# A change to a kernel

A Trainium2 kernel in Tile. Each change is traced through the code before it is run; then its result is given, and at the end why.

## The inputs

From the reference program:

~~~python
kernel_name = 'mk_gps_d1_gnn_r16_1fc262'
~~~

The reference program's inputs, by name, type and shape:

~~~text
x: float32 [3125, 256]
src: int32 [100000]
dst: int32 [100000]
L0_gnn_theta_w: float32 [256, 256]
L0_gnn_theta_b: float32 [256]
L0_gnn_phi_w: float32 [256, 256]
L0_gnn_phi_b: float32 [256]
L0_mix_w_qkv: float32 [1536, 256]
L0_mix_w_out: float32 [256, 512]
L0_mix_b_out: float32 [256]
L0_ffn_Wr: float32 [256, 8]
L0_ffn_br: float32 [8]
L0_ffn_ln_g: float32 [8, 256]
L0_ffn_ln_b: float32 [8, 256]
L0_ffn_W1: float32 [8, 256, 1024]
L0_ffn_b1: float32 [8, 1024]
L0_ffn_W2: float32 [8, 1024, 256]
L0_ffn_b2: float32 [8, 256]
~~~

## The kernel

This version passes the check below. Parts that the changes do not touch are left out, as marked.

~~~python
from contextlib import ExitStack
import concourse.bass as bass
import concourse.tile as tile
from concourse import mybir
from concourse._compat import with_exitstack
from concourse.masks import make_identity
F32 = mybir.dt.float32
BF16 = mybir.dt.bfloat16
I32 = mybir.dt.int32
I16 = mybir.dt.int16
U32 = mybir.dt.uint32
AF = mybir.ActivationFunctionType
OP = mybir.AluOpType
AX = mybir.AxisListType
PSUM = bass.MemoryType.PSUM
DRAM = bass.MemoryType.DRAM
P = 128
N = 3125
NT = 25
NP = NT * P
TAIL = N - (NT - 1) * P
D = 256
NE = 100000
T = 782
EP = P * T
HEADS, DH = 8, 64
INNER = HEADS * DH
E = 8
H = 1024
FC = H // P
SM = 4 + FC
EPS = 1e-5
NEG = -1.0e38
GROUPS = ((12, 25), (6, 12), (1, 6), (0, 1))
STEPS = (240, 161, 228, 153)
CAPS = (512, 256, 256)
G = len(GROUPS)
COL = [sum(STEPS[:g]) for g in range(G + 1)]
W = 8
WN = 5
LAG, STORED, PER_MIX = 6, 4, 6
PER_TILE = (5, 7, 4)
TICK = 1.25
ROWS = 256
KEYS = 391
KR = EP // KEYS
DUMP = NP
MAGIC = 1597463007.0
@with_exitstack
def gps_layer(ctx: ExitStack, tc: tile.TileContext, x, src, dst, thetaT, phiT, gbias, wq, wkvT,
              woT, bout, wr, br, small, w12, b2, out):
    nc = tc.nc
    keep = ctx.enter_context(tc.tile_pool(name="keep", bufs=1))
    dram = ctx.enter_context(tc.tile_pool(name="dram", bufs=1, space=DRAM))
    clock = {"now": 0.0, "edges": 0, "tasks": 0, "pe": 0.0}
    def on_pe(us):
        clock["pe"] = max(clock["pe"], clock["now"]) + us / TICK
    def row_index(ap):
        return bass.IndirectOffsetOnAxis(ap=ap, axis=0)
    issued = []
    ahead = []
    def behind(now):
        for a in now:
            for b in ahead:
                tc.add_manual_dep(a.ins, b.ins.name, mybir.DependencyInfo(
                    mybir.DependencyClass.NoSync, mybir.DependencyReason.DATA), reason="issue order")
        ahead[:] = now
        issued.extend(now)
    moved = []
    def move(queue, to, of):
        now = queue.dma_start(to, of)
        if moved:
            tc.add_manual_dep(now.ins, moved[-1].ins.name, mybir.DependencyInfo(
                mybir.DependencyClass.NoSync, mybir.DependencyReason.DATA), reason="issue order")
        moved[:] = [now]
    def gather(to, table, index):
        got = nc.gpsimd.indirect_dma_start(out=to, out_offset=None, in_=table, in_offset=row_index(index))
        behind([got])
    def scatter(*rows):
        put = []
        for table, index, of in rows:
            put.append(nc.gpsimd.indirect_dma_start(out=table, out_offset=row_index(index), in_=of, in_offset=None))
            for b in put[:-1]:
                tc.declare_no_dep(put[-1].ins, b.ins, reason="distinct rows")
        behind(put)
    b_d = dram.tile([NP, D], F32, name="b_d")
    s_d = dram.tile([EP + 1, D], F32, name="s_d")
    xs_d = [dram.tile([E * cap + 2 * P * (GROUPS[g][1] - GROUPS[g][0]), D], F32, name=f"xs_d{g}")
            for g, cap in enumerate(CAPS)]
    ys_d = [dram.tile([E * cap + 1, D], F32, name=f"ys_d{g}") for g, cap in enumerate(CAPS)]
    ident = keep.tile([P, P], F32, name="ident")
    make_identity(nc, ident)
    win = ExitStack()
    wide = win.enter_context(tc.tile_pool(name="win", bufs=WN))
    mm = win.enter_context(tc.tile_pool(name="mm", bufs=2, space=PSUM))
    early = ExitStack()
    ea = early.enter_context(tc.tile_pool(name="early", bufs=1))
    apart = keep.tile([P, P], F32, name="apart")
    nc.gpsimd.iota(apart, pattern=[[1, P]], base=0, channel_multiplier=-1, allow_small_or_imprecise_dtypes=True)
    before = keep.tile([P, P], F32, name="before")
    nc.vector.tensor_scalar(before, apart, 0.0, None, op0=OP.is_gt)
    def to_next(pool, apart):
        one_more = pool.tile([P, P], F32, name="one_more")
        nc.vector.tensor_scalar(one_more, apart, -1.0, None, op0=OP.is_equal)
        wraps = pool.tile([P, P], F32, name="wraps")
        nc.vector.tensor_scalar(wraps, apart, float(P - 1), None, op0=OP.is_equal)
        return one_more, wraps
    following = to_next(ea, apart)
    one_less = ea.tile([P, P], F32, name="one_less")
    nc.vector.tensor_scalar(one_less, apart, 1.0, None, op0=OP.is_equal)
    wraps_b = ea.tile([P, P], F32, name="wraps_b")
    nc.vector.tensor_scalar(wraps_b, apart, float(1 - P), None, op0=OP.is_equal)
    ones = keep.tile([P, P], F32, name="ones")
    nc.vector.memset(ones, 1.0)
    count = keep.tile([P, E], F32, name="count")
    nc.gpsimd.iota(count, pattern=[[1, E]], base=0, channel_multiplier=0, allow_small_or_imprecise_dtypes=True)
    one_h = keep.tile([P, 1], BF16, name="one_h")
    nc.vector.memset(one_h, 1.0)
    node = keep.tile([P, NT], F32, name="node")
    nc.gpsimd.iota(node, pattern=[[P, NT]], base=0, channel_multiplier=1, allow_small_or_imprecise_dtypes=True)
    lane = node[:, 0:1]
    eps = keep.tile([P, 1], F32, name="eps")
    nc.vector.memset(eps, EPS)
    real = keep.tile([P, 1], F32, name="real")
    nc.vector.tensor_scalar(real, lane, float(TAIL), None, op0=OP.is_lt)
    dstI = ea.tile([P, T], I32, name="dstI")
    srcI = keep.tile([P, T], I32, name="srcI")
    cut = keep.tile([P, T], F32, name="cut")
    x_sb = keep.tile([P, NT, D], F32, name="x_sb")
    SPLIT = GROUPS[0][0]
    xn_lo = keep.tile([P, SPLIT, D], F32, name="xn_lo")
    xn_hi = keep.tile([P, NT - SPLIT, D], F32, name="xn_hi")
    def xn2(i):
        return xn_lo[:, i, :] if i < SPLIT else xn_hi[:, i - SPLIT, :]
    def xnT(i, c=None):
        rows = xn2(i).rearrange("p (c k) -> p c k", c=2)
        return rows if c is None else rows[:, c, :]
    end_i = keep.tile([P, NT], I32, name="end_i")
    to_node = keep.tile([P, G, NT], F32, name="to_node")
    through = keep.tile([P, G, P], BF16, name="through")
    am_w = keep.tile([P, 2, 2 * D], F32, name="am_w")
    bias = keep.tile([1, 2 * D], F32, name="bias")
    wr_sb = keep.tile([P, 2, E], F32, name="wr_sb")
    br_sb = keep.tile([1, E], F32, name="br_sb")
    b2_sb = keep.tile([E, D], F32, name="b2_sb")
    sm = keep.tile([P, SM, E], F32, name="sm")
    table = keep.tile([P, 1], F32, name="table")
    bad = keep.tile([P, 2 * G - 1], F32, name="bad")
    share = keep.tile([P, 2, NT], F32, name="share")
    slot_i = keep.tile([P, 2, NT], I32, name="slot_i")
    from_i = keep.tile([P, 2, NT], I32, name="from_i")
    full = keep.tile([P, E], F32, name="full")
    nc.vector.memset(bad, 0.0)
    def rows_of(of, g):
        return of[P * COL[g]:P * COL[g + 1]].rearrange("(p t) -> p t", t=STEPS[g])
    x_rows = x[0:(NT - 1) * P].rearrange("(i p) d -> p i d", p=P)
    def load_x():
        nc.vector.memset(x_sb[:, NT - 1, :], 0.0)
        for i0 in range(0, NT - 1, 6):
            move(nc.sync, x_sb[:, i0:i0 + 6, :], x_rows[:, i0:i0 + 6, :])
        move(nc.sync, x_sb[0:TAIL, NT - 1, :], x[(NT - 1) * P:N])
    def moments(pool, of, n):
        st = pool.tile([P, nc.vector.BN_STATS_DIM], F32, name=f"st{n}")
        nc.vector.bn_stats(st, of)
        mv = pool.tile([P, nc.vector.BN_AGGR_DIM], F32, name=f"mv{n}")
        nc.vector.bn_aggr(mv, st)
        return mv[:, 0:1], mv[:, 1:2]
    def normalize(to, of, mean, rs):
        nc.vector.tensor_scalar(to, of, mean, rs, op0=OP.subtract, op1=OP.mult)
    def norm_stages(work, ps, i, wb=None, b_rows=None, held=None):
        mean, var = moments(work, x_sb[:, i, :], 0)
        rs = work.tile([P, 1], F32, name="rs")
# ... lines 173 to 175 left out
        xn = work.tile([P, D], F32, name="xn")
        normalize(xn, x_sb[:, i, :], mean, rs)
        tr = ps.tile([P, 2, P], F32, name="tr")
# ... lines 179 to 183 left out
        if wb is not None:
            bp = ps.tile([P, D], F32, name="bp")
# ... lines 186 to 188 left out
            if i % 5 == 0:
                held["bt"] = work.tile([P, 5, D], F32, name="bt", bufs=2)
            nc.scalar.copy(held["bt"][:, i % 5, :], bp)
            if i % 5 == 4:
                move(nc.sync, b_rows[:, i - 4:i + 1, :], held["bt"])
    def skewed(pieces, stages, also):
        pieces = list(pieces)
        for k in range(len(pieces) + max(ago for _, ago in stages)):
            for stage, ago in stages:
                if 0 <= k - ago < len(pieces):
                    next(pieces[k - ago], None)
            if k in also:
                also[k]()
    def search(pool, work, ps, flat):
        table = flat.rearrange("(r t) -> r t", t=KEYS)
        ends = work.tile([P, 2], I32, name="ends")
        with nc.allow_non_contiguous_dma(reason="one edge of each run"):
            for k in range(2):
                move(nc.sync, ends[:, k:k + 1], table[k * P:(k + 1) * P, KEYS - 1:KEYS])
        ends_f = work.tile([P, 2], F32, name="ends_f")
        nc.vector.tensor_copy(ends_f, ends)
        row = work.tile([P, NP], I16, name="row")
        nc.gpsimd.iota(row, pattern=[[1, NP]], base=0, channel_multiplier=0)
        past_p = ps.tile([P, NT, 2], F32, name="past_p")
        for k in range(2):
            past = work.tile([P, NP], BF16, name="past")
# ... lines 215 to 217 left out
        run = pool.tile([P, NT], F32, name="run")
        nc.vector.tensor_reduce(run, past_p, AX.X, OP.add)
        keys = {}
        def fetch():
            run_i = pool.tile([P, NT], I32, name="run_i")
            nc.vector.tensor_copy(run_i, run)
            for i in reversed(range(NT)):
                keys[i] = pool.tile([P, KEYS], I32, name=f"keys{i}")
                gather(keys[i], table, run_i[:, i:i + 1])
        return run, keys, fetch
    def places(pool, ps, run, keys, bound, following):
        upto = pool.tile([P, NT + 1], F32, name="upto")
        nc.vector.memset(upto[:, NT:NT + 1], 0.0)
        for i in reversed(range(NT)):
            hit = pool.tile([P, KEYS], BF16, name="hit", bufs=2)
# ... lines 233 to 236 left out
        next_p = ps.tile([P, NT], F32, name="mm")
# ... lines 238 to 240 left out
        has = pool.tile([P, NT], F32, name="has")
# ... lines 242 to 245 left out
    def borders(pool, ps, firsts, lasts, ok, following):
        n = len(firsts)
        fl = pool.tile([P, 2, n + 1], F32, name="fl")
        for g in range(n):
# ... lines 250 to 253 left out
        next_p = ps.tile([P, n], F32, name="mm")
# ... lines 255 to 257 left out
        to = pool.tile([P, n], F32, name="to")
        nc.vector.tensor_tensor(to, fl[:, 1, 0:n], next_p, OP.not_equal)
        nc.vector.tensor_scalar(to, to, ok, None, op0=OP.mult)
        valid = pool.tile([P, n], F32, name="valid")
        nc.vector.tensor_scalar(valid, fl[:, 1, 0:n], 0.0, None, op0=OP.is_ge)
        nc.vector.tensor_tensor(to, to, valid, OP.mult)
        dump = pool.tile([P, 1], F32, name="dump")
# ... lines 265 to 270 left out
        new = pool.tile([P, P], F32, name="new")
        rows = pool.tile([P, 2, P], F32, name="rows")
        for g in range(n):
            rows_p = ps.tile([P, 2, P], F32, name="mm")
# ... lines 275 to 277 left out
            if g == 0:
                nc.vector.memset(new[:, 0:1], 1.0)
            else:
                nc.vector.tensor_tensor(new[:, 0:1], rows_p[:, 0, 0:1], rows[:, 1, P - 1:P], OP.not_equal)
            rows = pool.tile([P, 2, P], F32, name="rows")
# ... lines 283 to 287 left out
    def cuts(dstI, lo, hi):
        nc.vector.tensor_tensor(cut[:, lo + 1:hi], dstI[:, lo + 1:hi], dstI[:, lo:hi - 1], OP.not_equal)
        nc.vector.tensor_scalar(cut[:, lo + 1:hi], cut[:, lo + 1:hi], NEG, None, op0=OP.mult)
    def fold(g, j, t, last):
        if last is not None:
            nc.vector.scalar_tensor_tensor(g[:, j, :], last, cut[:, t:t + 1], g[:, j, :], op0=OP.add, op1=OP.max)
        return g[:, j, :]
    def carry(pool, ps, g, last, chain, carried):
        lt_p = ps.tile([P, 2, P], F32, name="mm")
# ... lines 297 to 300 left out
        st = pool.tile([P, 2, P], F32, name="ct", bufs=2)
        for c in range(2):
            nc.vector.tensor_tensor_scan(st[:, c, :], through[:, g, :], lt_p[:, c, :],
                                         chain[0][:, c, P - 1:P] if chain else 0.0, op0=OP.add, op1=OP.max)
        chain[:] = [st]
        yield 2
        cr_p = ps.tile([P, D], F32, name="mm")
# ... lines 308 to 311 left out
        cr = pool.tile([P, D + 1], F32, name=f"cr{g}", bufs=1)
# ... lines 313 to 315 left out
    def last_rows(work, i, table):
        r1 = work.tile([P, D], F32, name="r1", bufs=4)
        gather(r1, table, end_i[:, i:i + 1])
        return r1
    def without_edges(ps, i):
        am = ps.tile([P, 2 * D], F32, name="mm")
        nc.tensor.matmul(am, ones[0:1, :], bias, start=True, stop=False)
        for c in range(2):
            nc.tensor.matmul(am, xnT(i, c), am_w[:, c, :], start=False, stop=False)
        nc.tensor.matmul(am[:, D:2 * D], ident, x_sb[:, i, :], start=False, stop=True)
        on_pe(3.1)
        yield 3
        nc.scalar.copy(xn2(i), am[:, 0:D])
        nc.scalar.copy(x_sb[:, i, :], am[:, D:2 * D])
    def roots(work, v):
        y = work.tile([P, 2], F32, name="root")
        nc.vector.tensor_scalar(y.bitcast(I32), v.bitcast(I32), -0.5, MAGIC, op0=OP.mult, op1=OP.add)
        nc.vector.tensor_scalar(v, v, -0.5, None, op0=OP.mult)
        for _ in range(3):
            t = work.tile([P, 2], F32, name="root_t")
            nc.vector.tensor_mul(t, y, y)
            nc.vector.tensor_mul(t, t, v)
            nc.vector.scalar_tensor_tensor(y, t, 1.5, y, op0=OP.add, op1=OP.mult)
        return y
    def token_tile(work, ps, i, r1, slices, carried, top, top_i, newton=False, then=None):
        xi = x_sb[:, i, :]
        at_once = then is not None
        def after(ticks):
            return min(ticks, 1) if at_once else ticks
        picks = []
        for g in slices:
            picks.append(work.tile([P, P], F32, name="oh", bufs=G))
            nc.vector.tensor_scalar(picks[-1], apart, to_node[:, g, i:i + 1], None, op0=OP.is_equal)
        yield after(3)
        while slices[-1] not in carried:
            yield 1
        r2 = ps.tile([P, D + 1], F32, name="am")
        for k, g in enumerate(slices):
            nc.tensor.matmul(r2, picks[k], carried[g], start=(k == 0), stop=(k == len(slices) - 1))
        on_pe(0.65 * len(slices))
        yield after(3)
        none = work.tile([P, 1], F32, name="none")
# ... lines 358 to 364 left out
        rs = work.tile([P, 2], F32, name="rs1")
# ... lines 366 to 368 left out
        if newton:
            rs = roots(work, rs)
            yield 1
        else:
            nc.scalar.activation(rs, rs, AF.Sqrt)
            yield after(4)
            nc.vector.reciprocal(rs, rs)
        off = work.tile([P, 1], F32, name="off")
        nc.vector.scalar_tensor_tensor(off, mean, -1.0, rs[:, 0:1], op0=OP.mult, op1=OP.mult)
        xt = work.tile([P, D], F32, name="xt")
        nc.scalar.activation(xt, xi, AF.Identity, bias=off, scale=rs[:, 0:1])
        if then:
            nc.scalar.activation(table, eps, AF.Gelu)
            both = work.tile([P, 1], F32, name="both")
            nc.vector.tensor_mul(both, rs[:, 0:1], rs[:, 1:2])
            normalize(xn2(i), xi, mean, both)
            then()
        else:
            nc.scalar.activation(xn2(i), xt, AF.Copy, scale=rs[:, 1:2])
        yield after(3)
        tr = ps.tile([P, 2, P], F32, name="mm")
# ... lines 390 to 393 left out
        xtT = work.tile([P, 2, P], F32, name="xtT", bufs=1)
        nc.scalar.copy(xtT, tr)
        yield after(2)
        lg = ps.tile([P, E], F32, name="mm")
        nc.tensor.matmul(lg, ones[0:1, :], br_sb, start=True, stop=False)
        for c in range(2):
            nc.tensor.matmul(lg, xtT[:, c, :], wr_sb[:, c, :], start=False, stop=(c == 1))
        on_pe(0.5)
        yield after(4)
        nc.vector.max(top, lg)
        nc.vector.max_index(top_i, top, lg)
    def shares(ro, i0, i1, top, top_i, made):
        nt = i1 - i0
        s0, s1 = share[:, 0, i0:i1], share[:, 1, i0:i1]
        nc.vector.tensor_sub(s1, top[:, :, 0], top[:, :, 1])
        nc.scalar.activation(s1, s1, AF.Tanh, scale=0.5)
        which = ro.tile([P, nt, 2], F32, name="which")
        nc.vector.tensor_copy(which, top_i[:, :, 0:2])
        pick = ro.tile([P, 2, nt, E], F32, name="pick")
        for k in range(2):
            nc.vector.tensor_tensor(pick[:, k], which[:, :, k:k + 1].to_broadcast([P, nt, E]),
                                    count[:, None, :].to_broadcast([P, nt, E]), OP.is_equal)
        made.append(pick)
        yield 3
        nc.vector.tensor_scalar(s0, s1, 0.5, 0.5, op0=OP.mult, op1=OP.add)
        nc.vector.tensor_scalar(s1, s1, -0.5, 0.5, op0=OP.mult, op1=OP.add)
    def slots(ro, ps, g, half, i0, i1, pick, taken):
        first, cap = GROUPS[g][0], CAPS[g]
        of_group = (GROUPS[g][1] - first) * P
        nt = i1 - i0
        took = ro.tile([P, nt, E], F32, name="took")
        nc.vector.tensor_add(took, pick[:, 0], pick[:, 1])
        if i1 == NT:
            nc.vector.tensor_scalar(took[:, nt - 1, :], took[:, nt - 1, :], real, None, op0=OP.mult)
        cnt_p = ps.tile([P, 2, nt, E], F32, name="mm")
        nc.tensor.matmul(cnt_p[:, 0], before, took, start=True, stop=True)
        nc.tensor.matmul(cnt_p[:, 1], ones, took, start=True, stop=True)
        goes_on = ro.tile([P, E, nt], F32, name="goes_on")
        nc.vector.memset(goes_on, 1.0)
        nc.vector.memset(goes_on[:, :, 0:1], 0.0)
        yield 3
        tot = ro.tile([P, E, nt], F32, name="tot")
        nc.vector.tensor_copy(tot, cnt_p[:, 1].rearrange("p i e -> p e i"))
        upto = ro.tile([P, E, nt], F32, name="upto_e")
        if taken:
            nc.vector.tensor_copy(upto[:, :, 0], tot[:, :, 0])
            nc.vector.tensor_add(tot[:, :, 0], tot[:, :, 0], taken[-1])
        all_in = ro.tile([P, E, nt], F32, name=f"all_in{half}")
        nc.vector.tensor_tensor_scan(all_in.rearrange("p e i -> p (e i)"), goes_on.rearrange("p e i -> p (e i)"),
                                     tot.rearrange("p e i -> p (e i)"), 0.0, op0=OP.mult, op1=OP.add)
        if taken:
            nc.vector.tensor_copy(tot[:, :, 0], upto[:, :, 0])
        taken.append(all_in[:, :, nt - 1])
        nc.vector.tensor_sub(upto, all_in, tot)
        rank = ro.tile([P, nt, E], F32, name="rank")
        nc.vector.tensor_tensor(rank, cnt_p[:, 0], upto.rearrange("p e i -> p i e"), OP.add)
        over = ro.tile([P, nt, E], F32, name="over")
        nc.vector.tensor_scalar(over, rank, float(cap), None, op0=OP.is_ge)
        lost = ro.tile([P, nt, E], F32, name="lost")
        nc.vector.tensor_tensor(lost, over, took, OP.mult)
        nc.vector.tensor_reduce(bad[:, 1 + 2 * g + half:2 + 2 * g + half], lost.rearrange("p i e -> p (i e)"), AX.X, OP.add)
        yield 1
        base = ro.tile([P, E], F32, name="base")
        nc.vector.tensor_scalar(base, count, float(cap), None, op0=OP.mult)
        nc.vector.tensor_tensor(rank, rank, base[:, None, :].to_broadcast([P, nt, E]), OP.add)
        dump = ro.tile([P, nt], F32, name="dump2")
        nc.vector.tensor_scalar(dump, node[:, i0:i1], float(E * cap - first * P), None, op0=OP.add)
        away = ro.tile([P, nt, E], F32, name="away")
        nc.vector.tensor_tensor(away, dump[:, :, None].to_broadcast([P, nt, E]), rank, OP.subtract)
        nc.vector.tensor_tensor(away, away, over, OP.mult)
        nc.vector.tensor_tensor(rank, rank, away, OP.add)
        yield 1
        mine = ro.tile([P, 2, nt, E], F32, name="mine")
        nc.vector.tensor_tensor(mine, pick, rank[:, None, :, :].to_broadcast([P, 2, nt, E]), OP.mult)
        slot_f = ro.tile([P, 2, nt], F32, name="slot_f")
        nc.vector.tensor_reduce(slot_f, mine, AX.X, OP.add)
        nc.vector.tensor_scalar(from_i[:, :, i0:i1], slot_f, float(E * cap), None, op0=OP.min)
        out2 = ro.tile([P, nt], F32, name="out2")
        nc.vector.tensor_scalar(out2, slot_f[:, 1, :], float(E * cap), float(of_group), op0=OP.is_ge, op1=OP.mult)
        nc.vector.tensor_tensor(slot_f[:, 1, :], slot_f[:, 1, :], out2, OP.add)
        nc.vector.tensor_copy(slot_i[:, :, i0:i1], slot_f)
    def rows_in(i):
        return P if i < NT - 1 else TAIL
    HALF = FC * D
    def first_of(w):
        return w.rearrange("p (c f k) -> p c f k", c=2, f=FC)
    def second_of(w):
        return w.rearrange("p (f d) -> p f d", f=FC)
    def load_w(pool, e, queue):
        w = pool.tile([P, 2 * HALF], F32, name="w")
        move(queue, w, w12[e])
        return first_of(w[:, 0:HALF]), second_of(w[:, HALF:2 * HALF])
    class Units:
        def __init__(self, ps, act, n, whole=False):
            self.ps, self.act, self.n, self.behind, self.whole = ps, act, n, None, whole
        def run(self, e, w1t, xe, w2t, done, between):
            n = self.n
            hT = []
            for f in range(FC):
                hp = self.ps.tile([P, ROWS], F32, name="hp")
                for c in range(2):
                    nc.tensor.matmul(hp[:, 0:n], w1t[:, c, f, :], xe[:, c, 0:n], start=(c == 0), stop=(c == 1))
                hT.append(self.act.tile([P, ROWS], F32, name="hT", bufs=14))
                nc.scalar.activation(hT[f][:, 0:n], hp[:, 0:n], AF.Gelu, bias=sm[:, 4 + f, e:e + 1])
                on_pe(n / P * 0.43)
                self.second(f)
                if f in between:
                    between[f]()
                yield
            self.second(FC)
            self.behind = [hT, w2t, done, {}]
        def second(self, f):
            if self.behind is None:
                return
            hT, w2t, done, yp = self.behind
            ns = self.n // P
            per = FC * ns // FC
            if f and f * per % FC == 0:
                done(f * per // FC - 1, yp[f * per // FC - 1])
            if f == FC:
                return
            for k in range(f * per, (f + 1) * per):
                r, q = k // FC, k % FC
                if q == 0:
                    yp[r] = self.ps.tile([P, D], F32, name="yp")
                nc.tensor.matmul(yp[r], hT[q][:, r * P:(r + 1) * P], w2t[:, q, :], start=(q == 0),
                                 stop=(q == FC - 1 and self.whole))
            on_pe(per * 0.43)
        def last(self):
            for f in range(FC + 1):
                self.second(f)
                yield
    def room(least=0.25):
        return max(least, clock["pe"] - clock["now"] - 2)
    class Stream:
        def __init__(self, wts, act, ps):
            self.wts, self.act, self.ps = wts, act, ps
            self.lots, self.through, self.open = [], set(), True
            self.held = {}
        def add(self, g):
            self.lots += [(g, e, h) for e in range(E) for h in range(CAPS[g] // ROWS)]
        def two(self, what, v):
            g, e, h = self.lots[2 * v]
            one = CAPS[g] == 2 * ROWS
            rows = what[g][e * CAPS[g]:e * CAPS[g] + 2 * ROWS]
            return rows.rearrange("(k p s) d -> p k s d", p=P, k=1 if one else 2)
        def at(self, to):
            return xn_hi[:, 4 * to:4 * to + 4, :]
        def as_two(self, rows, v):
            return rows.rearrange("p (k s) d -> p k s d", k=1 if CAPS[self.lots[2 * v][0]] == 2 * ROWS else 2)
        def rows(self, v):
            if 2 * v < len(self.lots) and ("xs", v) not in self.held:
                xs = self.held["xs", v] = self.at(v % 2)
                move(nc.scalar, self.as_two(xs, v), self.two(xs_d, v))
        def turn(self, u):
            if ("xs", u // 2) in self.held and ("tr", u) not in self.held:
                tr = self.held["tr", u] = self.ps.tile([P, 2, ROWS], F32, name="trf", bufs=1)
                for c in range(2):
                    for r in range(ROWS // P):
                        nc.tensor.transpose(tr[:, c, r * P:(r + 1) * P],
                                            self.held["xs", u // 2][:, u % 2 * 2 + r, c * P:(c + 1) * P], ident)
                on_pe(ROWS / P * 0.6)
        def scaled(self, u):
            if ("tr", u) in self.held and ("xe", u) not in self.held:
                e = self.lots[u][1]
                xe = self.held["xe", u] = self.act.tile([P, 2, ROWS], F32, name="xe")
                for c in range(2):
                    nc.scalar.activation(xe[:, c, :], self.held["tr", u][:, c, :], AF.Identity,
                                         bias=sm[:, 2 + c, e:e + 1], scale=sm[:, c, e:e + 1])
        def next_w(self, q):
            self.held["w", q] = load_w(self.wts, q % E, nc.scalar)
        def go(self):
            units = Units(self.ps, self.act, ROWS)
            u, q = 0, -1
            for k in range(3):
                self.next_w(k)
            while True:
                if u == len(self.lots):
                    for _ in units.last():
                        yield room()
                    units.behind = None
                    if not self.open:
                        break
                    while u == len(self.lots):
                        yield 1
                if ("xe", u) not in self.held:
                    self.rows(u // 2)
                    yield 8
                    self.turn(u)
                    yield 2
                    self.scaled(u)
                    yield 2
                g, e, h = self.lots[u]
                v = u // 2
                if u % 2 == 0:
                    ys = self.at(2) if v % 2 else self.act.tile([P, 4, D], F32, name="ys", bufs=1)
                def done(r, yp, u=u, ys=ys):
                    g, e, h = self.lots[u]
                    nc.tensor.matmul(yp, ident[0:E, e:e + 1].to_broadcast([E, P]), b2_sb, start=False, stop=True)
                    nc.scalar.copy(ys[:, u % 2 * 2 + r, :], yp)
                    if u % 2 and r:
                        move(nc.scalar, self.two(ys_d, u // 2), self.as_two(ys, u // 2))
                        if u + 1 == len(self.lots) or self.lots[u + 1][0] != g:
                            self.through.add(g)
                between = {4: lambda: self.turn(u + 1), 6: lambda: self.scaled(u + 1)}
                if u % 2 == 0:
                    between[1] = lambda: self.rows(v + 1)
                if h == 0:
                    q += 1
                    if q:
                        between[7] = lambda: self.next_w(q + 2)
                w1t, w2t = self.held["w", q]
                for _ in units.run(e, w1t, self.held["xe", u], w2t, done, between):
                    yield room()
                u += 1
            self.next_w(q + 3)
            for e in range(3):
                dense_w[e] = self.held["w", q + 1 + e]
            nc.scalar.activation(table, eps, AF.Sqrt)
            dense_half(3, 1, xn_hi[:, 0:FC, :].rearrange("p i d -> p (i d)"))
    def spread(pool, i, pick):
        by = pool.tile([P, 2, E], F32, name="by", bufs=1)
        for k in range(2):
            nc.vector.tensor_scalar(by[:, k, :], pick[:, k, 0, :], share[:, k, i:i + 1], None, op0=OP.mult)
        nc.vector.tensor_add(full, by[:, 0, :], by[:, 1, :])
    def dense_tile(act, ps, mm, i, shared, w, next_w):
        tr = mm.tile([P, 2, P], F32, name="mm")
        for c in range(2):
            nc.tensor.transpose(tr[:, c, :], xn2(i)[:, c * P:(c + 1) * P], ident)
        xT = act.tile([P, 2, P], F32, name="xT", bufs=1)
        nc.vector.tensor_copy(xT, tr)
        held = {}
        yield 1
        def scaled(e):
            if e < E:
                held["xe", e] = act.tile([P, 2, ROWS], F32, name="xe")
                for c in range(2):
                    nc.vector.tensor_scalar(held["xe", e][:, c, 0:P], xT[:, c, :], sm[:, c, e:e + 1],
                                            sm[:, 2 + c, e:e + 1], op0=OP.mult, op1=OP.add)
        scaled(0)
        o = act.tile([P, D], F32, name="o", bufs=1)
        def second_bias():
            bt_p = mm.tile([E, P], F32, name="mm")
            nc.tensor.transpose(bt_p, full, ident)
            bt = act.tile([E, P], F32, name="bt", bufs=1)
            nc.vector.tensor_copy(bt, bt_p)
            held["bt"] = bt
        def add_bias():
            bb = mm.tile([P, D], F32, name="mm")
            nc.tensor.matmul(bb, held["bt"], b2_sb, start=True, stop=True)
            nc.vector.tensor_add(x_sb[:, i, :], x_sb[:, i, :], bb)
        units = Units(ps, act, P, True)
        for e in range(E):
            def done(r, yp, e=e):
                if e == 0:
                    nc.vector.tensor_scalar(o, yp, full[:, 0:1], None, op0=OP.mult)
                else:
                    nc.vector.scalar_tensor_tensor(o, yp, full[:, e:e + 1], o, op0=OP.mult, op1=OP.add)
            between = {1: lambda e=e: scaled(e + 1)}
            if e == 1:
                between.update({3: second_bias, 5: add_bias})
            if e:
                between[7] = lambda e=e: next_w(e - 1)
            while e == 1 and not shared:
                yield 1
            for _ in units.run(e, w[e][0], held["xe", e], w[e][1], done, between):
                yield 1
        nc.vector.tensor_add(o, o, x_sb[:, i, :])
        for _ in units.last():
            yield 1
        n = rows_in(i)
        move(nc.sync, out[i * P:i * P + n, :], o[0:n])
    def all_of(steps):
        for _ in steps:
            pass
    ET = mybir.EngineType
    by_hand = ExitStack()
    by_hand.enter_context(tc.manual_schedule(engines={ET.PE, ET.DVE, ET.Activation, ET.SP}))
    first = ExitStack()
    work = first.enter_context(tc.tile_pool(name="first", bufs=3))
    once = first.enter_context(tc.tile_pool(name="once", bufs=1))
    ps1 = first.enter_context(tc.tile_pool(name="first_p", bufs=2, space=PSUM))
    ps0 = first.enter_context(tc.tile_pool(name="past_p", bufs=1, space=PSUM))
    wb = once.tile([P, 2, D], F32, name="wb")
    move(nc.scalar, am_w[:, :, 0:D], thetaT.rearrange("(c p) o -> p c o", p=P))
    move(nc.scalar, wb, phiT.rearrange("(c p) o -> p c o", p=P))
    run, keys, run_keys = search(ea, once, ps0, dst)
    load_x()
    nc.vector.tensor_sub(wb, wb, am_w[:, :, 0:D])
    for g in range(G):
        move(nc.sync, srcI[:, COL[g]:COL[g + 1]], rows_of(src, g))
        move(nc.sync, dstI[:, COL[g]:COL[g + 1]], rows_of(dst, g))
    b_rows = b_d.rearrange("(i p) d -> p i d", p=P)
    b_held = {}
    skewed((norm_stages(work, ps1, i, wb, b_rows, b_held) for i in range(NT)), ((4, 5), (3, 4), (2, 3), (1, 2), (0, 0)), {8: run_keys})
    first.close()
    ea = early.enter_context(tc.tile_pool(name="early2", bufs=1))
    wkv = ea.tile([P, 2, 2 * INNER], F32, name="wkv")
    move(nc.scalar, wkv, wkvT.rearrange("(c p) e -> p c e", p=P))
    mixp = early.enter_context(tc.tile_pool(name="mix", bufs=2))
    p1 = early.enter_context(tc.tile_pool(name="p1", bufs=1, space=PSUM))
    p2 = early.enter_context(tc.tile_pool(name="p2", bufs=2, space=PSUM))
    wq_sb = ea.tile([P, INNER // P, D], F32, name="wq_sb")
    wo_sb = ea.tile([P, INNER // P, D], F32, name="wo_sb")
    ok = ea.tile([P, 1], F32, name="ok")
    cuts(dstI, 0, STEPS[0])
    def loads():
        am_b = ea.tile([1, 3 * D], F32, name="am_b")
        move(nc.scalar, am_b[:, 0:D], bout)
        move(nc.scalar, am_b[:, D:3 * D], gbias)
        move(nc.scalar, wr_sb, wr.rearrange("(c p) e -> p c e", p=P))
        move(nc.scalar, br_sb, br)
        move(nc.scalar, b2_sb, b2)
        move(nc.scalar, sm, small)
        low = ea.tile([1, D], F32, name="low")
        nc.vector.memset(low, NEG)
        zero = ea.tile([P, 1, D], F32, name="zero")
# ... lines 711 to 713 left out
        nc.vector.tensor_copy(bias[:, D:2 * D], am_b[:, 0:D])
        move(nc.scalar, wq_sb, wq.rearrange("(r p) d -> p r d", p=P))
        move(nc.scalar, wo_sb, woT.rearrange("(r p) o -> p r o", p=P))
        yield 10
        move(nc.scalar, s_d[0:1, :], low)
        for g, cap in enumerate(CAPS):
            move(nc.scalar, ys_d[g][E * cap:E * cap + 1, :], zero[0:1, 0, :])
            fill = xs_d[g][0:E * cap].rearrange("(e p t) d -> e p t d", p=P, e=E)
            for e in range(E):
                yield 6
                move(nc.scalar, fill[e], zero.to_broadcast([P, cap // P, D]))
    def order():
        for g in range(1, G):
            cuts(dstI, COL[g], COL[g + 1])
            yield 1
        fl = ea.tile([P, 2, G + 1], F32, name="fl")
# ... lines 730 to 734 left out
        prev_p = mm.tile([P, G], F32, name="mm")
        nc.tensor.matmul(prev_p, one_less, fl[:, 1, 1:G + 1], start=True, stop=False)
        nc.tensor.matmul(prev_p, wraps_b, fl[:, 1, 0:G], start=False, stop=True)
        rises = ea.tile([P, T - 1], BF16, name="rises")
# ... lines 739 to 742 left out
        flag = ea.tile([P, 2 * G], F32, name="flag")
# ... lines 744 to 748 left out
        rise = ea.tile([P, 1], F32, name="rise")
# ... lines 750 to 752 left out
        all_p = mm.tile([P, 1], F32, name="mm")
# ... lines 754 to 762 left out
    dots_p = p1.tile([P, 4, P], F32, name="dots_p")
    def mixer_weights():
        wm = ea.tile([P, 2 * 2 * HEADS], F32, name="wm")
        wkv_h = wkv.rearrange("p c (h e) -> p (c h) e", e=DH)
        nc.vector.tensor_reduce(wm, wkv_h, AX.X, OP.add)
        nc.vector.tensor_scalar(wm, wm, 1.0 / DH, None, op0=OP.mult)
        nc.vector.tensor_tensor(wkv_h, wkv_h, wm[:, :, None].to_broadcast([P, 4 * HEADS, DH]), OP.subtract)
    def mixer(i):
        kv = p2.tile([P, 2, INNER], F32, name="kv")
# ... lines 772 to 776 left out
        sq = mixp.tile([P, 2 * HEADS, DH], F32, name="sq")
        nc.scalar.activation(sq, kv.rearrange("p k (h e) -> p (k h) e", e=DH), AF.Square)
        vn = mixp.tile([P, INNER], F32, name="vn")
        nc.scalar.copy(vn, kv[:, 1, :])
        yield 3
        var = mixp.tile([P, 2 * HEADS], F32, name="var")
        nc.vector.tensor_reduce(var, sq, AX.X, OP.add)
        yield 2
        rs = mixp.tile([P, 2 * HEADS], F32, name="rsk")
# ... lines 786 to 788 left out
        both = mixp.tile([P, HEADS], F32, name="both")
        nc.vector.tensor_mul(both, rs[:, 0:HEADS], rs[:, HEADS:2 * HEADS])
        kn = mixp.tile([P, HEADS, DH], F32, name="kn")
# ... lines 792 to 795 left out
        for r in range(4):
            nc.tensor.matmul(dots_p[:, r, :], vn[:, r * P:(r + 1) * P], knf[:, r * P:(r + 1) * P],
                             start=(i == 0 and r == 0), stop=(i == NT - 1), skip_group_check=True)
    def mixer_product():
        yield 6
        dt = ea.tile([P, 4, P], F32, name="dt")
# ... lines 802 to 806 left out
        gs = ea.tile([P, 4, D], F32, name="gs")
        for r in range(4):
            gp = mm.tile([P, D], F32, name="mm")
# ... lines 810 to 812 left out
        for c in range(2):
            mp = mm.tile([P, D], F32, name="mm")
# ... lines 815 to 819 left out
    def start(task, at=None):
        clock["tasks"] += 1
        tasks.append([clock["now"] if at is None else at, clock["tasks"], task])
    def tick():
        while True:
            due = [t for t in tasks if t[0] <= clock["now"]]
            if not due:
                return
            one = min(due)
            before_it = len(issued)
            wait = next(one[2], None)
            if wait is None:
                tasks.remove(one)
            else:
                one[0] += wait
            clock["now"] += len(issued) - before_it
    late = ExitStack()
    at_hand = {}
    chain = []
    def open_late():
        early.close()
        for name, n in (("tok", 2), ("route", 1), ("wts", 3), ("act", 2)):
            at_hand[name] = late.enter_context(tc.tile_pool(name=name, bufs=n))
        at_hand["ffp"] = late.enter_context(tc.tile_pool(name="ffp", bufs=2, space=PSUM))
        at_hand["amp"] = late.enter_context(tc.tile_pool(name="amp", bufs=1, space=PSUM))
        at_hand["ffn"] = Stream(at_hand["wts"], at_hand["act"], at_hand["ffp"])
        start(at_hand["ffn"].go())
    class Both:
        def tile(self, shape, dt, name):
            return (at_hand["amp"] if name == "am" else mm).tile(shape, dt, name=name)
# ... lines 850 to 852 left out
    def routed_tile(i, *args, **also):
        yield from token_tile(at_hand["tok"], both_ps, i, *args, **also)
        routed.add(i)
    def dispatch(g, half, i0, i1, top, top_i, taken):
        ro = at_hand["route"]
        while not all(i in routed for i in range(i0, i1)) or len(taken) < half:
            yield 1
        yield 1
        made = []
        at = i0 - GROUPS[g][0]
        rest = shares(ro, i0, i1, top[:, at:at + i1 - i0, :], top_i[:, at:at + i1 - i0, :], made)
        start(rest, clock["now"] + next(rest))
        yield from slots(ro, mm, g, half, i0, i1, made[0], taken)
        yield 3 if g == G - 2 else 6
        put = []
        for i in range(i0, i1):
            n = rows_in(i)
            for k in range(2):
                put.append((xs_d[g][:], slot_i[0:n, k, i:i + 1], xn2(i)[0:n]))
        scatter(*put)
    def group(g):
        i0, i1 = GROUPS[g]
        ro = at_hand["route"]
        top = ro.tile([P, i1 - i0, E], F32, name="top")
        top_i = ro.tile([P, i1 - i0, E], U32, name="top_i")
        rows = s_d[0:1 + P * COL[g + 1], :]
        slices = range(g + 1)
        while g == G - 1 and g - 1 not in at_hand["ffn"].through:
            yield 0.5
        start(carry(at_hand["tok"], mm, g, clock["last"], chain, carried))
        yield STORED if g < G - 1 else STORED - 1
        if g == G - 1:
            shared = []
            dense = dense_tile(at_hand["act"], at_hand["ffp"], mm, 0, shared, dense_w, next_dense)
            start(routed_tile(0, last_rows(at_hand["tok"], 0, rows), slices, carried, top[:, 0, :], top_i[:, 0, :],
                              then=lambda: start(dense)))
            while 0 not in routed:
                yield 1
            made = []
            yield from shares(ro, 0, 1, top, top_i, made)
            spread(at_hand["act"], 0, made[0])
            shared.append(True)
            return
        taken = []
        half = (i0 + i1 + 1) // 2
        waiting = [dispatch(g, 0, i0, half, top, top_i, taken), dispatch(g, 1, half, i1, top, top_i, taken)]
# ... lines 899 to 904 left out
        if g == 0:
            start(rest_without_edges())
        while any(t[2] is one for t in tasks for one in waiting):
            yield 1
        yield 5
# ... lines 910 to 915 left out
    odd = keep.tile([1, 1], I32, name="odd")
    def verdict():
        sum_p = mm.tile([1, 2 * G - 1], F32, name="mm")
        nc.tensor.matmul(sum_p, ones[:, 0:1], bad, start=True, stop=True)
        yield 4
        odd_f = keep.tile([1, 1], F32, name="odd_f")
        nc.vector.tensor_reduce(odd_f, sum_p, AX.X, OP.add)
        nc.vector.tensor_copy(odd, odd_f)
    def rest_without_edges():
        for i in (*range(6, 12), *range(1, 6), 0):
            start(without_edges(mm, i))
            yield 4
    dense_w = {}
    def dense_half(e, k, to):
        move(nc.sync, to, w12[e, :, k * HALF:(k + 1) * HALF])
        dense_w.setdefault(e, []).append((first_of, second_of)[k](to))
    def next_dense(e):
        if e < 3:
            dense_w[e + 5] = load_w(at_hand["wts"], e + 5, nc.sync)
    def combine(g, i, nt):
        y = wide.tile([P, W, D], F32, name="g")
# ... lines 937 to 947 left out
        n = rows_in(i)
        to = out[i * P:i * P + n] if nt == 1 else out[i * P:(i + nt) * P].rearrange("(t p) d -> p t d", p=P)
        move(nc.sync, to, rows[1][0:n, 0, :] if nt == 1 else rows[1])
    def combines(g):
        i0, i1 = GROUPS[g]
        whole = i1 - (i1 == NT)
        for i in range(i0, whole, W // 2):
            nt = min(W // 2, whole - i)
            start(combine(g, i, nt))
            yield 2 * nt
        if i1 == NT:
            start(combine(g, NT - 1, 1))
            yield 2
    def finale():
        for g in range(G - 1):
            while g not in at_hand["ffn"].through:
                yield 1
            yield from combines(g)
            if g == 0:
                for k in range(2):
                    dense_half(4, k, wide.tile([P, HALF], F32, name="g"))
    def starts(g):
        most = STEPS[g] - 6
        n = -(-most // W)
        at = [most * k // n for k in range(n + 1)] + [most + 4, STEPS[g]]
        return [(a, b - a) for a, b in zip(at, at[1:])]
    def folding():
        for g in range(G):
            last = None
            rows = s_d[1 + P * COL[g]:1 + P * COL[g + 1], :].rearrange("(p t) d -> p t d", t=STEPS[g])
            for w, (t0, n) in enumerate(starts(g)):
                for j in range(n):
                    while clock["edges"] < min(COL[g] + t0 + j + LAG, T):
                        yield 1
                    last = fold(wins[g, w], j, COL[g] + t0 + j, last)
                move(nc.sync, rows[:, t0:t0 + n, :], wins[g, w][:, 0:n, :])
            clock["last"] = last
            if g == 0:
# ... lines 986 to 1005 left out
    for g in range(G):
        for w, (t0, n) in enumerate(starts(g)):
            wins[g, w] = wide.tile([P, W, D], F32, name="g")
# ... lines 1009 to 1014 left out
    start(finale())
    while tasks:
        clock["now"] += 1
        clock["edges"] += 1
# ... lines 1019 to 1024 left out
    with tc.If(wrong > 0), tc.tile_pool(name="general", bufs=1) as ge:
        flat_d = dram.tile([EP], I32, name="flat_d")
        dstI = ge.tile([P, T], I32, name="dstI")
        with tc.tile_pool(name="sort", bufs=1) as so, tc.tile_pool(name="sort_w", bufs=2) as sw, \
                tc.tile_pool(name="sort_p", bufs=1, space=PSUM) as ps:
            LOW = 64
            rec = so.tile([P, T, 2], I32, name="rec")
            raw = so.tile([P, T], I32, name="raw")
            nc.sync.dma_start(raw, dst.rearrange("(p t) -> p t", p=P))
            nc.vector.tensor_scalar(rec[:, :, 0], raw, -1.0, float(N - 1), op0=OP.mult, op1=OP.add)
            raw = so.tile([P, T], I32, name="raw")
            nc.sync.dma_start(raw, src.rearrange("(p t) -> p t", p=P))
            nc.vector.tensor_copy(rec[:, :, 1], raw)
            digit = so.tile([P, T], I32, name="digit")
            key = so.tile([P, T], F32, name="key")
            all1 = so.tile([P, T], F32, name="all1")
            nc.vector.memset(all1, 1.0)
            pos = so.tile([P, T], F32, name="pos")
            posI = so.tile([P, T], I32, name="posI")
            num = so.tile([P, LOW], F32, name="num")
            for step in range(2):
                if step == 0:
                    nc.vector.tensor_scalar(digit, rec[:, :, 0], LOW - 1, None, op0=OP.bitwise_and)
                    kinds = LOW
                else:
                    nc.vector.tensor_scalar(digit, rec[:, :, 0], 6, None, op0=OP.logical_shift_right)
                    kinds = NP // LOW
                nc.vector.tensor_copy(key, digit)
                for v in range(kinds):
                    eq = sw.tile([P, T], F32, name="eq")
                    nc.vector.tensor_scalar(eq, key, float(v), None, op0=OP.is_equal)
                    nc.vector.tensor_reduce(num[:, v:v + 1], eq, AX.X, OP.add)
                pre_p = ps.tile([P, LOW], F32, name="pre_p")
                nc.tensor.matmul(pre_p[:, 0:kinds], before, num[:, 0:kinds], start=True, stop=True)
                tot_p = ps.tile([P, LOW], F32, name="tot_p")
                nc.tensor.matmul(tot_p[:, 0:kinds], ones, num[:, 0:kinds], start=True, stop=True)
                tot = sw.tile([P, LOW], F32, name="tot")
                nc.vector.tensor_copy(tot[:, 0:kinds], tot_p[:, 0:kinds])
                base = sw.tile([P, LOW], F32, name="base")
# ... lines 1064 to 1069 left out
                for v in range(kinds):
                    eq = sw.tile([P, T], F32, name="eq")
                    nc.vector.tensor_scalar(eq, key, float(v), None, op0=OP.is_equal)
                    run_ = sw.tile([P, T], F32, name="run")
# ... lines 1074 to 1077 left out
                rec_d = dram.tile([EP, 2], I32, name=f"rec_d{step}")
# ... lines 1079 to 1085 left out
        with tc.tile_pool(name="again", bufs=1) as ag, tc.tile_pool(name="again_w", bufs=2) as aw, \
                tc.tile_pool(name="again_mm", bufs=2, space=PSUM) as ps, \
                tc.tile_pool(name="again_p", bufs=1, space=PSUM) as ps1:
# ... lines 1089 to 1092 left out
            yes = ag.tile([P, 1], F32, name="yes")
# ... lines 1094 to 1101 left out
            for t0 in range(0, T, W):
                n = min(W, T - t0)
                g = aw.tile([P, W, D], F32, name="g")
# ... lines 1105 to 1111 left out
        with tc.tile_pool(name="all", bufs=2) as al, tc.tile_pool(name="all_w", bufs=2) as aw, \
                tc.tile_pool(name="all_p", bufs=2, space=PSUM) as ps, \
                tc.tile_pool(name="all_mm", bufs=1, space=PSUM) as pm:
            for i in range(NT):
                top = al.tile([P, 1, E], F32, name="top")
                top_i = al.tile([P, 1, E], U32, name="top_i")
# ... lines 1118 to 1120 left out
                w = {}
                def next_w(e):
                    if e + 2 < E:
                        w[e + 2] = load_w(aw, e + 2, nc.sync)
                for e in range(-2, 0):
                    next_w(e)
                spread(al, i, made[0])
                all_of(dense_tile(al, ps, pm, i, made, w, next_w))
def kernel(x, src, dst, L0_gnn_theta_w, L0_gnn_theta_b, L0_gnn_phi_w, L0_gnn_phi_b, L0_mix_w_qkv,
           L0_mix_w_out, L0_mix_b_out, L0_ffn_Wr, L0_ffn_br, L0_ffn_ln_g, L0_ffn_ln_b, L0_ffn_W1,
# ... lines 1131 to 1139 left out
    arrays = {
# ... lines 1141 to 1152 left out
        "small": small,
        "w12": np.concatenate([a(L0_ffn_W1).reshape(E, 2, P, H).transpose(0, 2, 1, 3).reshape(E, P, 2 * H),
                               a(L0_ffn_W2).reshape(E, FC, P, D).transpose(0, 2, 1, 3).reshape(E, P, FC * D)], axis=2),
        "b2": a(L0_ffn_b2),
# ... lines 1157 to 1159 left out
    args = [nc.dram_tensor(k, v.shape, mybir.dt.from_np(v.dtype), kind="ExternalInput").ap()
            for k, v in arrays.items()]
    args.append(nc.dram_tensor("out", (N, D), F32, kind="ExternalOutput").ap())
# ... lines 1163 to 1166 left out
~~~

## The check

Each version is built for the chip and then run in the instruction-level simulator with its race detector on. The run must end, and the outputs must be finite and agree with the reference within bounds. A version can fail by a data race, a semaphore race, a deadlock, NaN or inf, wrong values, a read of memory that it has not written, or a refusal by the build. The simulator fills memory that was never written with NaN and refuses most reads of bytes that still belong to an earlier tile. Tile gives a tile its slot at its first write; tiles of one tag take their slots in the order in which the code first writes them, while other ready work may be reordered; a deadlock over slots is found when the kernel is built. The race detector takes semaphore waits and drains, with what follows from them, as order. Queue order serves between TensorE's matmuls and transposes, except in the row-tile case below; on another engine it does not order a compute instruction's write after an earlier compute instruction's read, whatever the distance. It also counts as data races, when nothing orders them, two engines on one PSUM bank and 32-partition quadrant, reads included; two matmuls from different row tiles of one tiling mode into one bank and quadrant; and two Pool instructions in which different Q7 cores both read or both write the same 16 partitions, the cores being counted from each operand's start partition. A wait on an engine's compute instruction covers its earlier compute instructions. Most reads of SBUF or PSUM bytes last written under another tensor's name are refused, padding included.

## Change 1, to the kernel above

~~~diff
--- before.py
+++ after.py
@@ -479,9 +479,14 @@
         return w.rearrange("p (c f k) -> p c f k", c=2, f=FC)
     def second_of(w):
         return w.rearrange("p (f d) -> p f d", f=FC)
-    def load_w(pool, e, queue):
+    def load_w(pool, e, queue, parts=None):
         w = pool.tile([P, 2 * HALF], F32, name="w")
-        move(queue, w, w12[e])
+        if parts is None:
+            move(queue, w, w12[e])
+        else:
+            for k in range(0, 2 * HALF, HALF // 2):
+                part = slice(k, k + HALF // 2)
+                parts.append(lambda part=part: move(queue, w[:, part], w12[e, :, part]))
         return first_of(w[:, 0:HALF]), second_of(w[:, HALF:2 * HALF])
     class Units:
         def __init__(self, ps, act, n, whole=False):
@@ -530,6 +535,7 @@
             self.wts, self.act, self.ps = wts, act, ps
             self.lots, self.through, self.open = [], set(), True
             self.held = {}
+            self.parts = []
         def add(self, g):
             self.lots += [(g, e, h) for e in range(E) for h in range(CAPS[g] // ROWS)]
         def two(self, what, v):
@@ -560,8 +566,11 @@
                 for c in range(2):
                     nc.scalar.activation(xe[:, c, :], self.held["tr", u][:, c, :], AF.Identity,
                                          bias=sm[:, 2 + c, e:e + 1], scale=sm[:, c, e:e + 1])
-        def next_w(self, q):
-            self.held["w", q] = load_w(self.wts, q % E, nc.scalar)
+        def next_w(self, q, parts=None):
+            self.held["w", q] = load_w(self.wts, q % E, nc.scalar, parts)
+        def part(self):
+            if self.parts:
+                self.parts.pop(0)()
         def go(self):
             units = Units(self.ps, self.act, ROWS)
             u, q = 0, -1
@@ -601,11 +610,16 @@
                 if h == 0:
                     q += 1
                     if q:
-                        between[7] = lambda: self.next_w(q + 2)
+                        between[7] = lambda: (self.next_w(q + 2, self.parts), self.part())
+                at_step = dict(between)
+                for f in (0, 2, 5):
+                    between[f] = lambda f=f: (self.part(), at_step.get(f, int)())
                 w1t, w2t = self.held["w", q]
                 for _ in units.run(e, w1t, self.held["xe", u], w2t, done, between):
                     yield room()
                 u += 1
+            while self.parts:
+                self.part()
             self.next_w(q + 3)
             for e in range(3):
                 dense_w[e] = self.held["w", q + 1 + e]
~~~

### Trace

1. The hunks, in order.
 - `load_w` gains `parts=None`. With a list, it creates the `w` tile, issues no DMA, appends one lambda per 1024-column slice, and returns the same two views.
 - `Stream.__init__` adds `self.parts = []`.
 - `next_w` passes `parts` on, and `part()` pops and runs the oldest lambda.
 - `between[7]` now queues the pieces and runs one. Steps 0, 2 and 5 of every unit run one more.
 - After the loop, `while self.parts: self.part()` runs before `self.next_w(q + 3)`.
 Touched: tag `w` of pool `wts` (3 slots), DMAs on the ACT queue, and DRAM reads of `w12`. No PSUM tile changes.

2. Coverage of the tile. `HALF = FC * D` is 8 * 256 = 2048, so `range(0, 4096, 1024)` gives k = 0, 1024, 2048, 3072. The four slices are disjoint and cover columns 0 to 4095. Slices 0 and 1 hold the `c=0` and `c=1` halves of the first weights; slices 2 and 3 hold `f` = 0..3 and 4..7 of the second. Source and destination use the same slice, each [128, 1024] fp32, so shapes agree. Each DMA has 128 partitions in dim 0 and a contiguous last dim, HBM to SBUF without a cast, which the Trainium skill's DMA page allows on the ACT queue.

3. Could a lambda capture a late value? `part=part` binds the slice at creation. `w`, `e` and `queue` belong to one call of `load_w` and are not rebound there. In `go`, `lambda: (self.next_w(q + 2, self.parts), self.part())` reads `q` when called, at step 7 of the unit that just incremented it, so it means that unit's `q`. `at_step` is rebound each unit, but the lambdas of a unit run only in that unit.

4. Does the wrapping lose a step or recurse? `at_step = dict(between)` copies before the overrides. The copied keys are 4 and 6, sometimes 1 and 7; the overridden ones are 0, 2 and 5. The sets are disjoint, so `at_step.get(f, int)()` calls `int()`, which does nothing. Steps 1, 4, 6 and 7 keep their actions. No call returns to itself.

5. First trips, group 0, `CAPS[0]` = 512, two units per expert. `next_w(0..2)` pass no list and load whole tiles as before. Units u=0,1 have q=0: `if q:` is false, nothing is queued, and pops find an empty list. Unit u=2 has h=0, q=1: step 7 queues four pieces of w3 and issues piece 0. Unit u=3 has h=1: steps 0, 2, 5 issue pieces 1, 2, 3. The list is empty. Unit u=4 has q=2 and its step 7 queues w4. Weight w3 is first read in unit u=6, long after piece 3 is issued at u=3. The reads are of the bytes those four DMAs write, so Tile's dependencies make the matmuls wait on them.

6. Middle trips, groups 1 and 2, cap 256, one unit per expert. Unit with q=8: step 7 queues w10 and issues piece 0. Unit q=9: steps 0, 2, 5 issue pieces 1, 2, 3; then its step 7 queues w11. Four pops per four queued pieces, so no backlog grows. Unit q=10 is the first to read w10, and its last piece was emitted at step 5 of unit q=9. No matmul is emitted ahead of a write it needs.

7. Is a slot overwritten while still read? w10 takes the slot of w7 (10 mod 3 = 1, 7 mod 3 = 1). The last reads of w7 are second-layer matmuls delayed into unit q=8. There `per` is 2, so `second(7)` emits k = 14 and 15, the last of the 16. `run` calls `self.second(f)` before `between[f]()`, so these reads stand before piece 0 in program order. Piece 0, the first write, waits for the old tile's release; pieces 1 to 3 follow on the ACT queue, whose sequencer waited already. The wait is on the issuing sequencer before dispatch, so the later pieces are covered too. The same arithmetic holds for w3 over w0, whose final reads are in unit u=2.

8. Can that wait close a cycle? Piece 0 stands in the ACT stream where the whole load stood. It needs PE's `second(7)`, which reads `hT` tiles made by earlier Gelu instructions. PE's order places nothing before `second(7)` that needs a later ACT instruction than the piece: the eighth `hp` uses a slot freed by an earlier Gelu. Pieces 1 to 3 have their slot and touch disjoint columns, so no new slot wait arises. First writes under tag `w` keep the order w0, w1, w2, w3, since the list is first in, first out and only one tile is unfinished.

9. Does the `move` chain misbehave? Each lambda calls `move` when it runs, so the NoSync edge goes to the move most recently emitted, not to one at queue time. Edges point backwards in emission order, and no cycle forms with SP-queue moves.

10. Pause between groups. At the end of group 1, q=15 has queued w17 and issued piece 0; three remain. `units.last()` runs, then `while u == len(self.lots): yield 1`. Next is q=16, reading w16, complete since step 5 of q=15. Its steps 0, 2 and 5 finish w17. Nothing reads w17 during the pause. No other printed code writes tag `w` of `wts` until `next_dense`, after the stream ends.

11. The end. Group 2's last unit is q=23: step 7 queues w25 and issues one piece. After `break`, the new loop issues the other three. Then `next_w(26)` loads whole, over w23, whose last matmuls were emitted by `units.last()`. `dense_w[0..2]` get w24, w25, w26, that is experts 0, 1, 2, all with their DMAs emitted. Without the drain loop w25 would be three-quarters unwritten; the printed line closes that.

12. Remaining callers: `next_dense` and the fallback `next_w` pass no list and load whole. Views returned before the first write are legal in form: `all_in` is first written through a `rearrange` view. SBUF size is unchanged. Parts of `group`, which calls `add`, and the line clearing `open` are left out; their cadence only lengthens a pause, covered in step 10.

13. Weighing. No fault was met. The riskiest new access is the late pieces of w(q+2), which could have trailed their reader; the pops at 0, 2, 5 in the next unit and the closing drain loop settle it. The forecast is that the version will pass.

Verdict before the run: it passes the check (chance of passing: 92 in 100).

### Result

The version passed the check. It also gave the right result on a Trainium2 chip.

## Why change 1 passed

A near version deadlocked:

~~~text
DeadlockException: Deadlock detected!
Tile g_4419 (needed by I-4422, InstDMACopy from kernel.py::77) is waiting for a slot of tag 'g' (without tag= or offset=, a tile's tag is its name) of pool 'win' (bufs=5); all of that tag's slots are held by g_4024, g_4102, g_4183, g_4272, g_4348.
Tile w_4075 (needed by I-4099, InstDMACopy from kernel.py::71) is waiting for a slot of tag 'w' (without tag= or offset=, a tile's tag is its name) of pool 'wts' (bufs=3); all of that tag's slots are held by w_2729, w_2731, w_2733.
[cut]
~~~

From that version to this one:

~~~diff
--- before.py
+++ after.py
@@ -611,12 +611,14 @@
                     q += 1
                     if q:
-                        self.next_w(q + 2, self.parts)
+                        between[7] = lambda: (self.next_w(q + 2, self.parts), self.part())
                 at_step = dict(between)
-                for f in (1, 3, 5, 7):
-                    between[f] = lambda f=f: ((f > 6 or len(self.parts) > 2) and self.part(), at_step.get(f, int)())
+                for f in (0, 2, 5):
+                    between[f] = lambda f=f: (self.part(), at_step.get(f, int)())
                 w1t, w2t = self.held["w", q]
                 for _ in units.run(e, w1t, self.held["xe", u], w2t, done, between):
                     yield room()
                 u += 1
+            while self.parts:
+                self.part()
             self.next_w(q + 3)
             for e in range(3):
~~~

The risky place is the first write of a new weight tile, since Tile gives the slot then and `wts` has 3. In this version that write is piece 0, issued by `between[7]`. `run` calls `self.second(f)` before `between[f]()`, so at step 7 the last `second` matmuls of the expert three back (k = 14 and 15) already stand before it.

The near version queued the pieces before the unit and issued piece 0 at step 1, its list holding 4. The first such tile is w3, which needs w0's slot. w0 is still read by `second(2)` to `second(7)` of that unit. Of these, `second(4)` to `second(7)` follow, in PE order, `hp` tiles whose slots the Gelus of step 2 and later must free, and those Gelus stand behind the waiting DMA in the hand-ordered ACT stream. The message fits: w_4075 waits while w_2729, w_2731 and w_2733, likely w0 to w2, hold all slots. The `g` wait is likely a consequence. Slot-at-first-write is Tile's rule, as the check states; the message gives the waits and the holders, and the cycle is read from the code.

The near version also lacked `while self.parts:`. Its pops leave one piece of w25 unissued after the last unit (not run).

The trace in hindsight. The forecast was right. Steps 7 and 8 decided it: piece 0 follows `second(7)`, and nothing before those matmuls in PE order needs a later ACT instruction. Step 11 closed the tail: three of w25's four pieces remain, and the drain loop issues them. Step 12 rested partly on the left-out lines of `group` and on the unseen line that clears `open`; the pass settles that doubt for the simulator. The separate chip run gave the right result.

To carry over. When a prefetch into a rotating tag is split into pieces, check that the first piece is emitted after the last delayed read of the tile whose slot it takes, and that leftover pieces are issued before the tile's readers.
